# A change to a kernel

A Trainium2 kernel in raw Bass. Each change is traced through the code before it is run; then its result is given, and at the end why.

## The inputs

From the reference program:

~~~python
kernel_name = 'mk_adaln_d1_jaxref_r8_4af303'
_drawn_inputs = setup_inputs
def setup_inputs(seed: int=0):
    np.random.seed(seed)
    _w = jnp.asarray
    def _L0_attn_setup():
        import jax, jax.numpy as jnp
        import numpy as np
        D = 128
        H = 16
        HD = D // H
        EPS = 1e-06
        def _rmsnorm(x, w):
            xf = x.astype(jnp.float32)
            var = jnp.mean(xf * xf, axis=-1, keepdims=True)
            return (w * (xf * jax.lax.rsqrt(var + EPS))).astype(x.dtype)
        key = jax.random.key(seed)
        ks = jax.random.split(key, 10)
        B, N = (2, 256)
        s = 0.02
        return {'x': jax.random.normal(ks[0], (B, N, D), jnp.float32), 'Wq': jax.random.normal(ks[1], (D, D + H), jnp.float32) * s, 'bq': jnp.zeros((D + H,), jnp.float32), 'Wk': jax.random.normal(ks[2], (D, D), jnp.float32) * s, 'bk': jnp.zeros((D,), jnp.float32), 'Wv': jax.random.normal(ks[3], (D, D), jnp.float32) * s, 'bv': jnp.zeros((D,), jnp.float32), 'Wo': jax.random.normal(ks[4], (D, D), jnp.float32) * s, 'bo': jnp.zeros((D,), jnp.float32), 'qn_w': jnp.ones((HD,), jnp.float32), 'kn_w': jnp.ones((HD,), jnp.float32)}
    _L0_attn_in = _L0_attn_setup()
    def _L0_ffn_setup():
        import jax, jax.numpy as jnp
        import numpy as np
        TOP_K = 2
        key = jax.random.key(seed)
        k1, k2, k3 = jax.random.split(key, 3)
        B, S, H, E, D = (4, 128, 128, 32, 128)
        x = jax.random.normal(k1, (B, S, H), dtype=jnp.float32)
        router_w = jax.random.normal(k2, (E, H), dtype=jnp.float32) * (1.0 / np.sqrt(H))
        bound = float(np.sqrt(6.0 / ((1.0 + 0.01 ** 2) * H)))
        expert_weights = jax.random.uniform(k3, (E, H, D), dtype=jnp.float32, minval=-bound, maxval=bound)
        return {'x': x, 'router_w': router_w, 'expert_weights': expert_weights}
    _L0_ffn_in = _L0_ffn_setup()
    _L0_c = _w((lambda *s: np.random.randn(*s).astype(np.float32) * 0.05)(32, 128))
    _L0_wmod = _w((lambda *s: np.random.randn(*s).astype(np.float32) * 0.05)(128, 6 * 128) * 128 ** (-0.5))
    _d = {'L0_attn_x': _L0_attn_in['x'], 'L0_attn_Wq': _L0_attn_in['Wq'], 'L0_attn_bq': _L0_attn_in['bq'], 'L0_attn_Wk': _L0_attn_in['Wk'], 'L0_attn_bk': _L0_attn_in['bk'], 'L0_attn_Wv': _L0_attn_in['Wv'], 'L0_attn_bv': _L0_attn_in['bv'], 'L0_attn_Wo': _L0_attn_in['Wo'], 'L0_attn_bo': _L0_attn_in['bo'], 'L0_attn_qn_w': _L0_attn_in['qn_w'], 'L0_attn_kn_w': _L0_attn_in['kn_w'], 'L0_ffn_router_w': _L0_ffn_in['router_w'], 'L0_ffn_expert_weights': _L0_ffn_in['expert_weights'], 'L0_c': _L0_c, 'L0_wmod': _L0_wmod}
    _x0 = _d['L0_attn_x']
    _d['L0_attn_x'] = jax.random.normal(jax.random.fold_in(jax.random.key(seed), 1), (32, 256, 128), dtype=_x0.dtype)
    del _x0
    return _d
def setup_inputs(seed=0):
    import zlib
    import numpy as np
    out = dict(_drawn_inputs(seed))
    spreads = {'L0_attn_bq': (0.0, 0.8),
     'L0_attn_bk': (0.0, 2.0),
     'L0_attn_bv': (0.0, 0.8),
     'L0_attn_bo': (0.0, 0.3),
     'L0_attn_qn_w': (1.0, 0.6),
     'L0_attn_kn_w': (1.0, 0.6)}
    factors = {'L0_attn_Wq': 8.0, 'L0_attn_Wk': 8.0, 'L0_attn_Wv': 8.0, 'L0_attn_Wo': 8.0}
    for name, (base, spread) in spreads.items():
        noise = np.random.default_rng([zlib.crc32(name.encode()), seed]).standard_normal(out[name].shape)
        drawn = base * np.exp(spread * noise) if base else spread * noise
        out[name] = jnp.asarray(drawn.astype(out[name].dtype))
    for name, factor in factors.items():
        out[name] = (out[name] * factor).astype(out[name].dtype)
    return out
~~~

## The kernel

This version passes the check below. Parts that the changes do not touch are left out, as marked.

~~~python
import numpy as np
import concourse.bass as bass
import concourse.mybir as mybir
F32 = mybir.dt.float32
BF16 = mybir.dt.bfloat16
I32 = mybir.dt.int32
U32 = mybir.dt.uint32
ALU = mybir.AluOpType
ACT = mybir.ActivationFunctionType
AX = mybir.AxisListType
P = 128
NB, NT = 32, 256
TB = NT // P
H, HD = 16, 8
E, TOPK = 32, 2
TOK = NB * NT
QKVG = 3 * P + H
TERMS = (3, 2, 1)
DRAIN = NB + 3
ROWS = HD * sum(TERMS)
MROW = P - 2
GROUPS = H // 4
VW = 32
DENSE = 2
NS = NB - DENSE
QE = 8
QS = E // QE
CUTS = (0,8,16,24,30)
assert CUTS[-1] == NS
# ... lines 30 to 36 stand in the diff
MIX = 2 * TB + 1
REGION = UR + NT * max(hi - lo for lo, hi in zip(CUTS, CUTS[1:]))
ROWS_E = E * REGION
TABLE_STEPS = 10
LEADS = 8
HEADS = TB * 2 * H
# ... lines 43 to 46 left out
        self.c, self.par, self.set = c, c % 2, c % SETS
        self.lo, self.hi = CUTS[c], CUTS[c + 1]
# ... lines 49 to 56 left out
def chunk_of(n):
    return next(k for k in CHUNKS if k.lo <= n < k.hi)
LN_EPS, RMS_EPS = 1e-5, 1e-6
MEAN_SCALE = (LN_EPS / RMS_EPS / HD) ** 0.5
W_SCALE = (LN_EPS / RMS_EPS) ** 0.5
SCALE = float(HD) ** -0.5
PR = 8
# ... lines 64 to 71 stand in the diff
    for k in CHUNKS:
        k.base = g
        for local in range(k.groups):
            at = max(at, k.start)
            if len(groups.get(at, [])) == (PS if at < DRAIN else PD):
                at += 1
            if at < STEPS:
                groups.setdefault(at, []).append((k, g, local))
            else:
                behind.append((k, g, local))
            g += 1
        k.end = min(at + 1, STEPS)
# ... lines 84 to 90 stand in the diff
                n += 1
    return groups, combined, behind
GROUPS_IN, COMBINED_IN, BEHIND = schedule()
COMBINED = sum(len(ns) for ns in COMBINED_IN.values())
def groups_of(s):
    return GROUPS_IN.get(s, [])
def groups_until(g, i):
# ... lines 98 to 115 stand in the diff
    if i < LAST.lo - COMBINED:
        return COMBINED + i
    n = i - max(LAST_TURN, LAST.lo - COMBINED) + LAST.lo
    return n if n >= LAST.lo else None
# ... lines 120 to 142 left out
BANK = {"wdT": 1, "hT": 0, "qkv0": 1, "qkv1": 0, "qkT": 0, "mT": 1, "o20": 1, "o21": 0, "onT": 0, "wo": 0, "h2T": 1, "lg": 0, "rank": 1, "tab": 1}
GA, GABO, SB, CB, GB, MODS = range(6)
def build(nc, x, Wq, bq, Wk, bk, Wv, bv, Wo, bo, qn_w, kn_w, router_w, expert_w, c_in, wmod, out):
# ... lines 146 to 151 left out
    def sem(name):
        return ctx.enter_context(nc.semaphore(name))
    def dram(name, shape, dt=F32):
        return nc.dram_tensor(name, shape, dt, kind="Internal").ap()
    with ctx:
        mod_d = dram("mod_d", (NB, MODS * P))
# ... lines 158 to 160 left out
        x1_d = dram("x1_d", (NB, NT, P))
        xs_d = [dram(f"xs_d{i}", (ROWS_E, P)) for i in range(SETS)]
        ys_d = [dram(f"ys_d{k.c}", (k.units * UR, P)) for k in CHUNKS]
        ident = sb("ident", [P, P])
# ... lines 165 to 207 left out
        qkvg = sb("qkvg", [P, 2, TB, QKVG])
        sq = sb("sq", [P, TB, 2 * P])
        qn = sb("qn", [P, TB, 2 * P])
# ... lines 211 to 220 left out
        pr = sb("pr", [P, PR, TB, NT])
# ... lines 222 to 227 left out
        mod_o = sb("mod_o", [P, 2, 4, P])
# ... lines 229 to 231 left out
        h2a = sb("h2a", [P, TB, P])
        h2 = sb("h2", [P, 2, TB, P])
# ... lines 234 to 270 left out
        x1_f = sb("x1_f", [P, FB, TB, P])
        gb_f = sb("gb_f", [P, FB, P])
        yw = sb("yw", [P, TB, P])
        yc = sb("yc", [P, TB, P])
        yb = sb("yb", [P, TB, P])
        of = sb("of", [P, FB, TB, P])
        ydw = sb("ydw", [P, TB, P])
        h2Td = sb("h2Td", [P, DENSE, NT])
        maskd = sb("maskd", [P, DENSE, TB, E])
        wd = sb("wd", [P, TB, E])
        wr = sb("wr", [P, TB, E])
        wd3 = sb("wd3", [P, TB, 3, E], BF16)
        wdT = sb("wdT", [3 * E, DENSE, NT], BF16)
        ident_b = sb("ident_b", [P, P], BF16)
# ... lines 285 to 290 stand in the diff
        o_ps = ps("o_ps", [P, 512])
        misc = [ps(f"misc{i}", [P, 512]) for i in range(2)]
        ring = [t[:].rearrange("p a b -> p (a b)") for t in st_ps]
# ... lines 294 to 319 left out
        sq_d, ss_d, qn_d = (sem(n) for n in ("sq_d", "ss_d", "qn_d"))
        qkT_ps, hi_d, rest_d, mid_d, lo_d = (sem(n) for n in ("qkT_ps", "hi_d", "rest_d", "mid_d", "lo_d"))
# ... lines 322 to 326 left out
        v_d, eg_d = sem("v_d"), sem("eg_d")
        st_r, exp_d = sem("st_r"), sem("exp_d")
        pv_d, oT_d = sem("pv_d"), sem("oT_d")
# ... lines 330 to 332 left out
        x1_st = [sem(f"x1_st{i}") for i in range(2)]
        xh2_d, h2a_d, h2_d = (sem(n) for n in ("xh2_d", "h2a_d", "h2_d"))
        h2T_ps, h2T_d, lg_ps, lg_d, top_d, topi_d, dlg_d, elg_d, esum_d, rsum_d, p_d, idxa_d, oh_d, mask_d = (
            sem(n) for n in ("h2T_ps", "h2T_d", "lg_ps", "lg_d", "top_d", "topi_d", "dlg_d", "elg_d", "esum_d",
# ... lines 337 to 339 left out
        scat = [sem(f"scat{i}") for i in range(2)]
# ... lines 341 to 343 left out
        xt_ld = [sem(f"xt_ld{i}") for i in range(XB)]
        xsT_ps, xsT_d, ye_ps, ye_d = sem("xsT_ps"), sem("xsT_d"), sem("ye_ps"), sem("ye_d")
        yt_st = [sem(f"yt_st{i}") for i in range(YB)]
# ... lines 347 to 352 stand in the diff
        xn_ld, od_st = sem("xn_ld"), sem("od_st")
        out_st = [sem(f"out_st{i}") for i in range(FB)]
        def score_bank(b, h):
            return PLACE["head", b.n, h] % RINGS
        def wait(eng, s, n):
            if isinstance(n, int) and n <= 0:
                return
            eng.wait_ge(s, n)
# ... lines 361 to 368 left out
        def norm_stage(ahead, b0, b4):
            lo = 0 if b0 is not None else HEADS if ahead is not None else HEADS + TB
# ... lines 371 to 382 left out
        def of_sparse(task):
            def call(b, *which):
                if b is not None and b.n < NS:
                    task(b, *which)
            return call
        def dense_of(b):
            return b.n - NS
        def dense_rows(d):
# ... lines 391 to 396 stand in the diff
        def run(step):
            for s, *batches in steps():
                step(s, *batches)
        lead_stores = [8] * SETS
        def unit_values(engine, chunk, lo, n, most):
            return nc.values_load_multi_w_load_instructions(
                table[0:1, chunk.par, lo:lo + n], engines=[engine], min_val=0, max_val=most,
                skip_runtime_bounds_check_because="the table holds rows and columns of whole units only")[1]
        block = ctx.enter_context(nc.Block())
        @block.sync
        def _(sp):
# ... lines 408 to 418 left out
            def mod_rows(dst, s, b, lo, n):
                row = mod_d[b, lo * P:(lo + n) * P] if isinstance(b, int) else \
                    mod_d[bass.ds(b, 1), lo * P:(lo + n) * P].rearrange("o f -> (o f)")
                sp.dma_start(dst, row.partition_broadcast(P)).then_inc(s, 16)
# ... lines 423 to 436 left out
            def load_x_out(b):
                if isinstance(b.n, int) and b.n == 0:
                    sp.wait_ge(mod_st, 16)
                wait(sp, h2_d, b.n - 1)
                load_x(x_o[:, b.par], xo_ld[b.par], b.n)
                mod_rows(mod_o[:, b.par].rearrange("p a f -> p (a f)"), xo_ld[b.par], b.n, GA, 4)
            @of_batch
            def store_x1(b):
                wait(sp, x1_done, b.n + 1)
                dst = x1_d[b.n] if isinstance(b.n, int) else x1_d[bass.ds(b.n, 1)].rearrange("o t f -> (o t) f")
                sp.dma_start(dst.rearrange("(p t) f -> p t f", t=TB), x1[:, b.par]).then_inc(x1_st[b.par], 16)
# ... lines 448 to 484 left out
            def rows_complete(chunk):
                for i in range(2):
                    sp.wait_ge(scat[i], 16 * TOPK * TB * ((chunk.hi + 1 - i) // 2))
                sp.wait_ge(lead_st[chunk.set], 16 * lead_stores[chunk.set])
                sp.wait_ge(table_d, chunk.c + 1)
            def load_group(chunk, g, local):
                if local == 0:
                    rows_complete(chunk)
                wait(sp, xsT_ps, g - (XB - 1))
                rows = unit_values(mybir.EngineType.SP, chunk, local * UG, UG, ROWS_E - UR)
                for k in range(UG):
                    sp.dma_start(xs_sb[:, g % XB, k, :], xs_d[chunk.set][bass.ds(rows[k], UR), :]).then_inc(xt_ld[g % XB], 16)
            def load_groups(s):
                for group in groups_of(s):
                    load_group(*group)
            def final_loads(b):
                sp.wait_ge(x1_st[b % 2], 16 * (b // 2 + 1))
                wait(sp, of_d, b - (FB - 1))
                sp.dma_start(x1_f[:, b % FB], x1_d[b].rearrange("(p t) f -> p t f", t=TB)).then_inc(f_ld[b % FB], 16)
                mod_rows(gb_f[:, b % FB], f_ld[b % FB], b, GB, 1)
            def dense_loads(d):
                sp.wait_ge(x1_st[(NS + d) % 2], 16 * ((NS + d) // 2 + 1))
                sp.wait_ge(pv_d, GROUPS * NB)
                rows, gate = dense_rows(d)
                sp.dma_start(rows, x1_d[NS + d].rearrange("(p t) f -> p t f", t=TB)).then_inc(xn_ld, 16)
                mod_rows(gate, xn_ld, NS + d, GB, 1)
            def dense_store(d):
                sp.wait_ge(od_d, d + 1)
# ... lines 513 to 520 stand in the diff
                load_x_out(b4)
                load_heads(b2, 1)
                load_groups(s + 1)
                if s > 0:
                    load_x_norm(ahead)
                for n in combined_in(s - 2):
                    final_store(n)
                store_parts(b1)
                for n in combined_in(s):
                    final_loads(n)
# ... lines 531 to 553 stand in the diff
                sp.wait_ge(out_st[i], 16 * ((NS + FB - 1 - i) // FB))
            sp.wait_ge(od_st, 16 * DENSE)
        @block.gpsimd
        def _(gp):
# ... lines 558 to 560 left out
            nc.gpsimd.affine_select(out=ident[:], in_=ones_f[:], pattern=[[1, P]], compare_op=ALU.is_equal,
# ... lines 562 to 575 left out
            def copy_v(b):
                wait(gp, qkv_d, TB * (b.n + 1))
                wait(gp, pv_d, GROUPS * (b.n - 1))
# ... lines 579 to 634 left out
            def x_plus_bias(b):
                wait(gp, xo_ld[b.par], 32 * (b.nth + 1))
                wait(gp, x1_done, b.n)
                gp.nop(nofuse=True)
                nc.gpsimd.tensor_tensor(xga[:], x_o[:, b.par], mod_o[:, b.par, 1:2, :].broadcast_to([P, TB, P]),
                                        ALU.add).then_inc(xga_d, 1)
            @of_batch
            def scale_wo(b):
                wait(gp, xo_ld[b.par], 32 * (b.nth + 1))
                wait(gp, wo_ps, b.n - 1)
                gp.nop(nofuse=True)
                nc.gpsimd.tensor_tensor(wo_b[:, b.par], wo[:], mod_o[:, b.par, 0, :], ALU.mult).then_inc(wob_d, 1)
# ... lines 647 to 662 left out
            def less_largest(b):
                wait(gp, top_d, b.n + 1)
                wait(gp, elg_d, b.n)
                gp.nop(nofuse=True)
                nc.gpsimd.tensor_tensor(dlg[:, :, 0:E], lg[:], top[:, :, 0:1].broadcast_to([P, TB, E]), ALU.subtract).then_inc(dlg_d, 1)
                nc.gpsimd.tensor_tensor(dlg[:, :, E:E + TOPK], top[:, :, 0:TOPK], top[:, :, 0:1].broadcast_to([P, TB, TOPK]),
                                ALU.subtract).then_inc(dlg_d, 1)
            @of_batch
            def chosen(b):
                wait(gp, oh_d, b.n + 1)
                wait(gp, rank_ps, min(b.n, NS))
                gp.nop(nofuse=True)
                nc.gpsimd.tensor_tensor(mask[:] if b.n < NS else maskd[:, dense_of(b)], oh[:, 0], oh[:, 1],
                                        ALU.add).then_inc(mask_d, 1)
# ... lines 677 to 692 left out
            def keep_weights(b):
                wait(gp, rsum_d, b.n + 1)
                gp.nop(nofuse=True)
                nc.gpsimd.tensor_tensor(p_all[:, bass.ts(b.n, TOPK * TB)].rearrange("p (j t) -> p j t", t=TB),
                                        elg[:, :, E:E + TOPK].rearrange("p t j -> p j t"),
                                        rsum[:].unsqueeze(1).broadcast_to([P, TOPK, TB]), ALU.mult).then_inc(p_d, 1)
# ... lines 699 to 726 left out
            def gather_in(s, *ks):
                for n in combined_in(s):
                    gather(n, ks)
            def attention_step(s, ahead, b0, b1, b2, b3, b4, b5, b6, b7, b8):
# ... lines 731 to 748 left out
                scatter(b6, 0)
                scatter(b6, 1)
                keep_weights(b8)
                scatter(b6, 2)
                less_largest(b6)
                norm_qk(b0, 0)
                norm_qk(b0, 1)
# ... lines 756 to 764 stand in the diff
                else:
                    drain_step(s, *batches)
            run(step)
            for n in range(COMBINED, NS):
                gather(n, range(TOPK * TB))
        @block.scalar
        def _(act):
# ... lines 772 to 879 left out
            def h2_transposed(b):
                wait(act, h2T_ps, b.n + 1)
                wait(act, lg_ps, b.n)
                nc.scalar.activation(h2T[:] if b.n < NS else h2Td[:, dense_of(b)], misc[BANK["h2T"]][:, 0:NT],
                                     ACT.Copy).then_inc(h2T_d, 1)
# ... lines 885 to 901 left out
            def router_exp(b):
                wait(act, dlg_d, 2 * (b.n + 1))
                wait(act, esum_d, b.n)
                wait(act, p_d, b.n)
                nc.scalar.activation(elg[:], dlg[:], ACT.Exp).then_inc(elg_d, 1)
# ... lines 907 to 918 left out
            def group_in(s, i):
                if i < len(groups_of(s)):
                    rows_in(groups_of(s)[i][1])
            def group_back(s, i):
                if i < len(groups_of(s)):
                    rows_back(groups_of(s)[i][1])
            def group_stored(s, i):
                if i < len(groups_of(s)):
                    store_group(*groups_of(s)[i])
            def attention_step(s, ahead, b0, b1, b2, b3, b4, b5, b6, b7, b8):
# ... lines 929 to 961 left out
                h2_transposed(b5)
                norms_seed(ahead, b0, b4)
                if s == 0:
                    act.wait_ge(first_ps, 5)
                    nc.scalar.activation(rwT[:], mx_ps[0][:].rearrange("p a b -> p (a b)")[:, 0:E], ACT.Copy).then_inc(rwT_done, 1)
                router_exp(b7)
# ... lines 968 to 994 stand in the diff
                    attention_step(s, *batches)
                else:
                    drain_step(s, *batches)
            run(step)
            rows_in(BEHIND[0][1])
            for i, (chunk, g, local) in enumerate(BEHIND):
                if i + 1 < len(BEHIND):
# ... lines 1002 to 1007 stand in the diff
            v.memset(eps[:, 0:1], LN_EPS).then_inc(dve_const, 1)
            v.memset(eps[:, 1:2], RMS_EPS).then_inc(dve_const, 1)
            v.memset(k_aug[1][:].bitcast(F32), 0.0).then_inc(k1_zero, 1)
            dve.wait_ge(silu, 1)
            v.tensor_scalar(sgn[:], sc[:], 1.0, None, ALU.add).then_inc(silu, 1)
# ... lines 1013 to 1015 left out
            v.tensor_tensor(sc[:], c_sb[:], mag[:], ALU.mult).then_inc(silu, 1)
            @of_norms
            def norms_stats(k, part, ahead, b0, b4):
                if ahead is not None:
                    wait(dve, xp_ld[ahead.par], 16 * (ahead.nth + 1))
# ... lines 1021 to 1028 left out
            def norms_aggregate(k, part, ahead, b0, b4):
                wait(dve, st_d, k + 1)
                dve.nop(nofuse=True)
                for t in range(TB if ahead is None else 0, TB if b4 is None else 2 * TB):
                    ins = v.bn_aggr(mv[:, :, HEADS + t], st[:, t])
                ins.then_inc(mv_d, 1)
# ... lines 1035 to 1152 left out
            def logits_out(b):
                wait(dve, lg_ps, b.n + 1)
                wait(dve, dlg_d, 2 * b.n)
                v.tensor_copy(lg[:].rearrange("p t e -> p (t e)"), misc[BANK["lg"]][:, 0:TB * E]).then_inc(lg_d, 1)
            @of_batch
            def top_logits(b):
                wait(dve, lg_d, b.n + 1)
                dve.nop(nofuse=True)
                for t in range(TB):
                    ins = v.max(top[:, t], lg[:, t])
                ins.then_inc(top_d, 1)
            @of_batch
            def top_experts(b):
                wait(dve, top_d, b.n + 1)
                wait(dve, idxa_d, min(b.n, NS))
                dve.nop(nofuse=True)
                for t in range(TB):
                    ins = v.max_index(topi[:, t], top[:, t], lg[:, t])
                ins.then_inc(topi_d, 1)
            @of_batch
            def one_hot(b):
                wait(dve, topi_d, b.n + 1)
                wait(dve, mask_d, b.n)
                wait(dve, ohr_d, min(b.n, NS))
                v.tensor_tensor(oh[:], iota_e[:].unsqueeze(1).unsqueeze(1).broadcast_to([P, TOPK, TB, E]),
                                topi[:, :, 0:TOPK].rearrange("p t j -> p j t").unsqueeze(3).broadcast_to([P, TOPK, TB, E]),
                                ALU.is_equal).then_inc(oh_d, 1)
            @of_batch
            def router_sum(b):
                wait(dve, elg_d, b.n + 1)
                v.tensor_reduce(esum[:], elg[:, :, 0:E], AX.X, ALU.add).then_inc(esum_d, 1)
            @of_batch
            def router_inverse(b):
                wait(dve, esum_d, b.n + 1)
                wait(dve, p_d, b.n)
                v.reciprocal(rsum[:], esum[:]).then_inc(rsum_d, 1)
# ... lines 1189 to 1243 left out
            def table_out(s):
                for chunk in CHUNKS:
                    if s == chunk.table_at:
                        dve.wait_ge(tab_ps, chunk.c + 1)
                        v.tensor_copy(table[0:1, chunk.par, :], misc[BANK["tab"]][0:1, 0:2 * P]).then_inc(table_d, 1)
# ... lines 1249 to 1269 left out
            def quarter(u):
# ... lines 1271 to 1274 left out
                wait(dve, h2T_d, NS + d + 1)
                wait(dve, yd_ps, u - 1)
                for j in range(4):
                    dve.wait_ge(wb_ps, 4 * u + j + 1)
                    v.tensor_tensor(hw[u % 2][:, 2 * j * NT:2 * (j + 1) * NT].rearrange("p (e t) -> p e t", t=NT),
                                    misc[j % 2][:].rearrange("p (e t) -> p e t", t=NT),
                                    h2Td[:, d].unsqueeze(1).broadcast_to([P, 2, NT]), ALU.mult).then_inc(hw_d, 1)
            def dense_out(d):
                wait(dve, yd_ps, QS * (d + 1))
                dve.wait_ge(xn_ld, 32 * DENSE)
                rows, gate = dense_rows(d)
                for t in range(TB):
                    ins = v.tensor_tensor(ydw[:, t], dense_bank[t][:, 0:P], gate, ALU.mult)
                ins.then_inc(yd_d, 1)
                wait(dve, yd_d, d + 1)
                v.tensor_tensor(rows, rows, ydw[:], ALU.add).then_inc(od_d, 1)
            def dense(u):
# ... lines 1292 to 1300 stand in the diff
            def combine(b):
# ... lines 1302 to 1308 stand in the diff
                for t in range(TB):
                    pair = b * (TOPK * TB) + TB + t
                    wait(dve, mix_d, MIX * b + t + 1)
# ... lines 1312 to 1321 stand in the diff
                max_head(b2, 5)
                top_experts(b6)
                table_in(s, 0)
                max_head(b2, 6)
                table_in(s, 1)
                rest_part(b1)
# ... lines 1328 to 1376 left out
            def x_plus_bias(b):
                wait(dve, xo_ld[b.par], 32 * (b.nth + 1))
                wait(dve, x1_done, b.n)
                dve.wait_ge(xga_d, b.n)
                v.tensor_tensor(xga[:], x_o[:, b.par], mod_o[:, b.par, 1:2, :].broadcast_to([P, TB, P]),
                                ALU.add).then_inc(xga_d, 1)
            @of_batch
            def scale_wo(b):
                wait(dve, xo_ld[b.par], 32 * (b.nth + 1))
                wait(dve, wo_ps, b.n - 1)
                dve.wait_ge(wob_d, b.n)
                v.tensor_tensor(wo_b[:, b.par], wo[:], mod_o[:, b.par, 0, :], ALU.mult).then_inc(wob_d, 1)
            @of_batch
            def scale_ln2(b):
                wait(dve, xh2_d, b.n + 1)
                wait(dve, h2_d, b.n)
                dve.wait_ge(h2a_d, b.n)
                v.tensor_tensor(h2a[:], xh2[:], mod_o[:, b.par, 3:4, :].broadcast_to([P, TB, P]), ALU.mult).then_inc(h2a_d, 1)
# ... lines 1395 to 1404 stand in the diff
                wait(dve, elg_d, b.n)
                dve.wait_ge(dlg_d, 2 * b.n)
                v.tensor_tensor(dlg[:, :, 0:E], lg[:], top[:, :, 0:1].broadcast_to([P, TB, E]), ALU.subtract).then_inc(dlg_d, 1)
                v.tensor_tensor(dlg[:, :, E:E + TOPK], top[:, :, 0:TOPK], top[:, :, 0:1].broadcast_to([P, TB, TOPK]),
                                ALU.subtract).then_inc(dlg_d, 1)
            @of_batch
            def chosen(b):
                wait(dve, oh_d, b.n + 1)
                wait(dve, rank_ps, min(b.n, NS))
                dve.wait_ge(mask_d, b.n)
                v.tensor_tensor(mask[:] if b.n < NS else maskd[:, dense_of(b)], oh[:, 0], oh[:, 1],
                                ALU.add).then_inc(mask_d, 1)
            @of_sparse
            def chosen_ranks(b):
# ... lines 1419 to 1421 left out
                v.tensor_tensor(ohr[:].rearrange("p j t e -> p j (t e)"), oh[:].rearrange("p j t e -> p j (t e)"),
                                rk[:].rearrange("p t e -> p (t e)").unsqueeze(1).broadcast_to([P, TOPK, TB * E]),
                                ALU.mult).then_inc(ohr_d, 1)
            @of_sparse
            def keep_index(b):
                wait(dve, topi_d, b.n + 1)
                dve.wait_ge(idxa_d, b.n)
                v.tensor_copy(idx_all[:, bass.ts(b.n, TOPK * TB)].rearrange("p (j t) -> p j t", t=TB),
                              topi[:, :, 0:TOPK].rearrange("p t j -> p j t")).then_inc(idxa_d, 1)
            @of_batch
            def keep_weights(b):
                wait(dve, rsum_d, b.n + 1)
                dve.wait_ge(p_d, b.n)
                if b.n >= NS:
# ... lines 1436 to 1438 left out
                    v.tensor_tensor(wd[:], elg[:, :, 0:E], rsum[:].unsqueeze(2).broadcast_to([P, TB, E]),
                                    ALU.mult).then_inc(p_d, 1)
                    wait(dve, p_d, b.n + 1)
                    v.tensor_tensor(wd[:], wd[:], maskd[:, d], ALU.mult).then_inc(wd_done, 1)
# ... lines 1443 to 1451 left out
                v.tensor_tensor(p_all[:, bass.ts(b.n, TOPK * TB)].rearrange("p (j t) -> p j t", t=TB),
                                elg[:, :, E:E + TOPK].rearrange("p t j -> p j t"),
                                rsum[:].unsqueeze(1).broadcast_to([P, TOPK, TB]), ALU.mult).then_inc(p_d, 1)
            @of_sparse
            def keep_slot(b):
                wait(dve, slot_d, b.n + 1)
                dve.wait_ge(slota_d, b.n)
                v.tensor_copy(slot_all[:, bass.ts(b.n, TOPK * TB)], slot[:, b.par]).then_inc(slota_d, 1)
# ... lines 1460 to 1505 stand in the diff
                else:
                    drain_step(s, *batches)
            run(step)
            def turn(i):
                if i < 4:
                    look_up(LAST, i)
                for u in quarters_at(i):
# ... lines 1513 to 1521 stand in the diff
        @block.tensor
        def _(pe):
            t_ = nc.tensor
            pe.wait_ge(gp_const, 4)
            pe.wait_ge(silu, 4)
            t_.transpose(misc[0][:, 0:NB], sc[:], ident[0:NB, 0:NB]).then_inc(first_ps, 1)
            pe.wait_ge(cT_done, 1)
            pe.wait_ge(wm_ld, 16)
            for k in range(2):
                last = t_.matmul(misc[1][:, k * NB:(k + 1) * NB], wm[:, k * P:(k + 1) * P], cT[:], start=True, stop=True)
            last.then_inc(first_ps, 1)
            pe.wait_ge(w_ld, 16 * 8)
            pe.wait_ge(saT_d, 1)
            t_.matmul(st_ps[0][0:NB].rearrange("p a b -> p (a b)")[:, 0:QKVG], saT[:], wqkv[:], start=True, stop=True).then_inc(first_ps, 1)
# ... lines 1536 to 1545 left out
            def take(item, b):
                bank = BANK[item]
# ... lines 1548 to 1552 left out
            def transpose_h1(b):
                wait(pe, xh1_d, b.n + 1)
                bank = take("hT", b)
                for t in range(TB):
                    last = t_.transpose(bank[:, t * P:(t + 1) * P], xh1[:, t], ident[:])
# ... lines 1558 to 1621 left out
            def probs_v(b, g):
# ... lines 1623 to 1627 left out
                for kc in range(TB):
                    for j in range(4):
                        h = 4 * g + j
                        last = t_.matmul(o_ps[32 * j:32 * j + VW, 0:NT], v_aug[b.par][:, kc, h, :],
                                         pr[:, h % PR, kc, :], start=(kc == 0), stop=(kc == TB - 1))
                last.then_inc(pv_d, 1)
            @of_batch
            def transpose_out(b, qc):
                wait(pe, oT_d, GROUPS * (b.n + 1))
                bank = take(f"o2{qc}", b)
                for g in range(GROUPS):
                    last = t_.transpose(bank[:, g * P:(g + 1) * P], oT[:, g, qc * P:(qc + 1) * P], ident[:])
                last.then_inc(o2_ps, 1)
            @of_batch
            def transpose_on(b):
                wait(pe, on_d, TB * (b.n + 1))
                bank = take("onT", b)
                for qc in range(TB):
                    last = t_.transpose(bank[:, qc * P:(qc + 1) * P], on[:, qc], ident[:])
                last.then_inc(onT_ps, 1)
            @of_batch
            def project_out(b):
                wait(pe, onT_d, b.n + 1)
                wait(pe, wob_d, b.n + 1)
                bank = take("wo", b)
                for qc in range(TB):
                    last = t_.matmul(bank[:, qc * P:(qc + 1) * P], onT[:, qc * P:(qc + 1) * P], wo_b[:, b.par], start=True, stop=True)
                last.then_inc(wo_ps, 1)
            @of_batch
            def transpose_h2(b):
# ... lines 1658 to 1664 stand in the diff
                wait(pe, h2T_d, b.n + 1)
                bank = take("lg", b)
                turned = h2T if b.n < NS else h2Td[:, dense_of(b)]
                for t in range(TB):
                    last = t_.matmul(bank[:, t * E:(t + 1) * E], turned[:, t * P:(t + 1) * P], rwT[:], start=True, stop=True)
                last.then_inc(lg_ps, 1)
            @of_sparse
            def count_before(b):
                wait(pe, mask_d, b.n + 1)
                bank = take("rank", b)
# ... lines 1675 to 1682 left out
            def turn_weights(b):
                if b.n >= NS:
# ... lines 1685 to 1687 left out
                    bank = take("wdT", b)
                    for t in range(TB):
                        last = t_.matmul(bank[0:3 * E, t * P:(t + 1) * P], wd3[:, t].rearrange("p a e -> p (a e)"), ident_b[:],
                                         start=True, stop=True)
                    last.then_inc(wdT_ps, 1)
            def quarter(u):
                d, done = u // QS, u - 1
                for j in range(4):
                    if u < DENSE * QS:
# ... lines 1697 to 1702 left out
                        for k in range(2):
                            e = QE * (u % QS) + 2 * j + k
                            last = t_.matmul(misc[m % 2][:, k * NT:(k + 1) * NT], sel[0:3 * E].rearrange("p h t -> p (h t)")[:, e * P:(e + 1) * P],
                                             wdT[:, d], start=True, stop=True)
                        last.then_inc(wb_ps, 1)
                    if done >= 0:
                        if j == 0:
                            pe.wait_ge(hw_d, 4 * u)
                            if done % QS == 0:
                                pe.wait_ge(oT_d, GROUPS * NB)
# ... lines 1713 to 1715 left out
                                wait(pe, yd_d, done // QS)
                            pe.nop(nofuse=True)
                        t = j // 2
                        for k in range(4 * (j % 2), 4 * (j % 2) + 4):
                            e = QE * (done % QS) + k
                            last = t_.matmul(dense_bank[t][:, 0:P], hw[done % 2][:, k * NT + t * P:k * NT + (t + 1) * P],
# ... lines 1722 to 1730 stand in the diff
                        pe.wait_ge(tab, TABLE_STEPS * (chunk.c + 1))
                        bank = take("tab", chunk)
                        for k in range(2):
                            last = t_.matmul(bank[0:1, k * P:(k + 1) * P], ucol[:, k:k + 1], ident[:], start=True, stop=True)
                        last.then_inc(tab_ps, 1)
            def rows_turned(g):
                pe.wait_ge(xt_ld[g % XB], 16 * UG * (g // XB + 1))
# ... lines 1738 to 1744 left out
                for k in range(UG):
                    last = t_.transpose(in_bank(g)[:, k * P:(k + 1) * P], xs_sb[:, g % XB, k, :], ident[:])
                last.then_inc(xsT_ps, 1)
            def rows_times_expert(chunk, g, local):
# ... lines 1749 to 1752 left out
                else:
                    pe.wait_ge(mx_d, H * NB)
                    pe.wait_ge(oT_d, GROUPS * NB)
# ... lines 1756 to 1758 left out
                for k in range(UG):
                    last = t_.matmul(out_bank(g)[:, k * P:(k + 1) * P], xsT[g % XB][:, k * P:(k + 1) * P],
                                     we[:, bass.ds(columns[k], P)], start=True, stop=True)
                last.then_inc(ye_ps, 1)
            def expert_rows(s, i):
                if i < len(groups_of(s)):
                    if s == INNER[0].start and i == 0:
                        pe.wait_ge(we_ld, 16)
                    rows_turned(groups_of(s)[i][1])
            def expert_out(s, i):
                if i < len(groups_of(s)):
                    pe.wait_ge(table_d, groups_of(s)[i][0].c + 1)
                    rows_times_expert(*groups_of(s)[i])
            def attention_step(s, ahead, b0, b1, b2, b3, b4, b5, b6, b7, b8):
# ... lines 1773 to 1821 left out
                logits(b5)
                scores_k(b2, 1)
                scores_k(b2, 2)
                table_turned(s)
                transpose_out(b3, 0)
                scores_q(b1, 4)
# ... lines 1828 to 1850 stand in the diff
                else:
                    drain_step(s, *batches)
            run(step)
            pe.wait_ge(table_d, LAST.c + 1)
            rows_turned(BEHIND[0][1])
            def turn(i):
# ... lines 1857 to 1867 left out
def kernel(**inputs):
# ... lines 1869 to 1872 left out
    for name in _INS:
        a = np.ascontiguousarray(inputs[name])
        arrays[f"in_{name}"] = a
        args.append(nc.dram_tensor(f"in_{name}", a.shape, mybir.dt.from_np(a.dtype), kind="ExternalInput").ap())
    args.append(nc.dram_tensor("out_x", (NB, NT, P), F32, kind="ExternalOutput").ap())
# ... lines 1878 to 1880 left out
~~~

## The check

Each version is built for the chip and then run in the instruction-level simulator with its race detector on. The run must end, and the outputs must be finite and agree with the reference within bounds. A version can fail by a data race, a semaphore race, a deadlock, NaN or inf, wrong values, a read of memory that it has not written, or a refusal by the build. The simulator fills memory that was never written with NaN and refuses most reads of bytes that still belong to an earlier tile.

## Change 1, to the kernel above

~~~diff
--- before.py
+++ after.py
@@ -30,7 +30,7 @@
 SETS = 3
 UR = P
 UG = 4
-PS, PD = 2, 3
+PS, PD = 2, 2
 XB = 4
 YB = 4
 FB = 4
@@ -64,8 +64,7 @@
 DEPTH = 9
 LAG = 5
 INNER, LAST = CHUNKS[:-1], CHUNKS[-1]
-DENSE_FROM = 40
-QTURN = 1
+QTURN = 4
 STEPS = NB + DEPTH - 1
 def schedule():
     groups, g, at, behind = {}, 0, 0, []
@@ -84,7 +83,7 @@
     combined, n = {}, 0
     for s in range(STEPS):
         combined[s] = []
-        for _ in range(1 if s < DRAIN else 2):
+        for _ in range(0 if s == STEPS - 1 else 1):
             ready = chunk_of(n).end + (s < DRAIN) if n < LAST.lo else STEPS
             if s >= ready:
                 combined[s].append(n)
@@ -98,18 +97,16 @@
     return (g - i + XB - 1) // XB
 def combined_in(s):
     return COMBINED_IN.get(s, [])
-def quarters_of(s):
-    lo = 3 * (s - DENSE_FROM)
-    return [u for u in range(lo, lo + 3) if 0 <= u < DENSE * QS]
-FIRST_BEHIND = min(max(3 * (STEPS - DENSE_FROM), 0), DENSE * QS)
 TURN_GROUPS, TURN_QUARTERS = 3, 1
 LAST_TURN = -(-len(BEHIND) // TURN_GROUPS)
 TURNS = max(LAST_TURN, LAST.lo - COMBINED) + LAST.hi - LAST.lo + 1
+LATE = NS - COMBINED
+LATE_BUNCH = 4
 def groups_at(i):
     return BEHIND[TURN_GROUPS * i:TURN_GROUPS * (i + 1)] if i >= 0 else []
 def quarters_at(i):
-    lo = FIRST_BEHIND + TURN_QUARTERS * (i - QTURN)
-    return [u for u in range(lo, lo + TURN_QUARTERS) if FIRST_BEHIND <= u < DENSE * QS]
+    lo = TURN_QUARTERS * (i - QTURN)
+    return [u for u in range(lo, lo + TURN_QUARTERS) if 0 <= u < DENSE * QS]
 def combined_at(i):
     if not 0 <= i < TURNS - 1:
         return None
@@ -285,6 +282,7 @@
         own = sb("own", [3 * E, E], BF16)
         sel = k_aug[0]
         hw = [q_aug[i][:].rearrange("p h t -> p (h t)").bitcast(F32) for i in range(2)]
+        h2d = sq[:].rearrange("p t f -> p (t f)").rearrange("p (d t f) -> p d t f", d=DENSE, f=P)
         x1_n = [v_aug[i][:].rearrange("p t h w -> p (t h w)") for i in range(2)]
         st_ps = [ps(f"st_ps{i}", [P, TB, NT]) for i in range(3)]
         mx_ps = [ps(f"mx_ps{i}", [P, TB, NT]) for i in range(2)]
@@ -347,6 +345,7 @@
         look = sem("look")
         yg_ld = [sem(f"yg_ld{i}") for i in range(FB)]
         f_ld = [sem(f"f_ld{i}") for i in range(FB)]
+        late_ld = [sem(f"late_ld{i}") for i in range(-(-LATE // LATE_BUNCH))]
         mix_d, of_d = sem("mix_d"), sem("of_d")
         wd_done, wdT_ps, wdT_done, sel_d, wb_ps = sem("wd_done"), sem("wdT_ps"), sem("wdT_done"), sem("sel_d"), sem("wb_ps")
         hw_d, yd_ps, yd_d, od_d = sem("hw_d"), sem("yd_ps"), sem("yd_d"), sem("od_d")
@@ -391,6 +390,16 @@
             at = (d % 2) * 3 * P
             return (x1_n[d // 2][:, at:at + TB * P].rearrange("p (t f) -> p t f", f=P),
                     x1_n[d // 2][:, at + TB * P:at + 3 * P])
+        def h2_of(b):
+            return h2[:, b.par] if b.n < NS else h2d[:, dense_of(b)]
+        def late_rows(n):
+            return pr[:].rearrange("p a t k -> p (a t k)")[:, (n - COMBINED) * TB * P:(n - COMBINED + 1) * TB * P].rearrange(
+                "p (t f) -> p t f", f=P)
+        def late_gate(n):
+            i, room = n - COMBINED, 2 * TB * QKVG // P
+            if i < room:
+                return qkvg[:].rearrange("p b t f -> p (b t f)")[:, i * P:(i + 1) * P]
+            return qn[:].rearrange("p t f -> p (t f)")[:, (i - room) * P:(i - room + 1) * P]
         def past_first(task, b):
             if b is not None and not (isinstance(b.n, int) and b.n == 0):
                 task(b)
@@ -513,8 +522,9 @@
                 sp.dma_start(out[NS + d].rearrange("(p t) f -> p t f", t=TB), dense_rows(d)[0]).then_inc(od_st, 16)
             def final_store(b):
                 sp.wait_ge(of_d, b + 1)
-                sp.dma_start(out[b].rearrange("(p t) f -> p t f", t=TB), of[:, b % FB]).then_inc(out_st[b % FB], 16)
-            def step(s, ahead, b0, b1, b2, b3, b4, b5, b6, b7, b8):
+                sp.dma_start(out[b].rearrange("(p t) f -> p t f", t=TB),
+                             of[:, b % FB] if b < COMBINED else late_rows(b)).then_inc(out_st[b % FB], 16)
+            def attention_step(s, ahead, b0, b1, b2, b3, b4, b5, b6, b7, b8):
                 if s == 0:
                     load_x_norm(ahead)
                 load_bias(b0)
@@ -531,23 +541,26 @@
                 load_heads(b1, 0)
                 store_x1(b4)
                 load_max_rows(b2)
-                if s == STEPS - 2:
-                    for d in range(DENSE):
-                        dense_loads(d)
+            def drain_step(s, ahead, b0, b1, b2, b3, b4, b5, b6, b7, b8):
+                load_x_out(b4)
+                load_groups(s + 1)
+                for n in combined_in(s):
+                    final_loads(n)
+                store_x1(b4)
+                for n in combined_in(s - 2):
+                    final_store(n)
+            def step(s, *batches):
+                if s < DRAIN:
+                    attention_step(s, *batches)
+                else:
+                    drain_step(s, *batches)
             run(step)
-            def turn(i, unsaved):
-                if combined_at(i + 1) is not None:
-                    final_loads(combined_at(i + 1))
-                    unsaved.append(combined_at(i + 1))
-                if len(unsaved) > (FB if combined_at(i + 1) is not None else 0):
-                    final_store(unsaved.pop(0))
-            for group in BEHIND[:XB]:
+            for group in BEHIND:
                 load_group(*group)
-            unsaved = [*combined_in(STEPS - 2), *combined_in(STEPS - 1)]
-            for i in range(-1, TURNS + FB):
-                turn(i, unsaved)
-                for group in BEHIND[XB + 2 * (i + 1):XB + 2 * (i + 2)]:
-                    load_group(*group)
+            for d in range(DENSE):
+                dense_loads(d)
+            for n in (*combined_in(STEPS - 2), *combined_in(STEPS - 1), *range(COMBINED, NS)):
+                final_store(n)
             for d in range(DENSE):
                 dense_store(d)
             for i in range(FB):
@@ -756,9 +769,10 @@
             def drain_step(s, ahead, b0, b1, b2, b3, b4, b5, b6, b7, b8):
                 if s == DRAIN:
                     scatter(b7, 3)
+                    gather_in(s, 0, 1)
                 for k in range(TOPK * TB):
                     scatter(b6, k)
-                gather_in(s, 0, 1, 2, 3)
+                gather_in(s, *((2, 3) if s == DRAIN else range(TOPK * TB)))
             def step(s, *batches):
                 if s < DRAIN:
                     attention_step(s, *batches)
@@ -968,27 +982,38 @@
                 out_transposed(b3, 3)
                 exp_head(b2, 0)
                 exp_head(b2, 1)
+            def late_loads(j):
+                if j == 0:
+                    act.wait_ge(pv_d, GROUPS * NB)
+                    act.wait_ge(v_d, NB)
+                    act.wait_ge(qkT_ps, NB)
+                for n in range(COMBINED + LATE_BUNCH * j, min(COMBINED + LATE_BUNCH * (j + 1), NS)):
+                    act.wait_ge(x1_st[n % 2], 16 * (n // 2 + 1))
+                    act.dma_start(late_rows(n), x1_d[n].rearrange("(p t) f -> p t f", t=TB)).then_inc(late_ld[j], 16)
+                    act.dma_start(late_gate(n), mod_d[n, GB * P:(GB + 1) * P].partition_broadcast(P)).then_inc(late_ld[j], 16)
             def drain_step(s, ahead, b0, b1, b2, b3, b4, b5, b6, b7, b8):
                 ln2_normalise(b5)
-                group_in(s, 0)
                 if s == DRAIN:
                     group_back(s - 1, 1)
                     group_stored(s - 1, 1)
+                router_exp(b7)
+                group_in(s, 0)
                 on_transposed(b4)
-                group_in(s, 1)
-                h2_transposed(b5)
-                router_exp(b7)
-                group_back(s, 0)
+                if s == DRAIN:
+                    group_back(s, 0)
+                    h2_transposed(b5)
+                else:
+                    h2_transposed(b5)
+                    group_back(s, 0)
+                group_stored(s, 0)
                 norms_log(ahead, b0, b4)
                 norms_seed(ahead, b0, b4)
-                group_stored(s, 0)
-                group_in(s, 2)
+                group_in(s, 1)
                 group_back(s, 1)
                 group_stored(s, 1)
-                group_back(s, 2)
-                group_stored(s, 2)
-                if s == DRAIN + 1:
+                if s == DRAIN + 2:
                     selectors()
+                    late_loads(0)
                 weights_turned(b8)
             def step(s, *batches):
                 if s < DRAIN:
@@ -1002,6 +1027,8 @@
                     rows_in(g + 1)
                 rows_back(g)
                 store_group(chunk, g, local)
+                if i % 3 == 0 and 0 < LATE_BUNCH * (i // 3 + 1) < LATE:
+                    late_loads(i // 3 + 1)
         @block.vector
         def _(dve):
             v = nc.vector
@@ -1292,9 +1319,6 @@
                 if u > QS and u % QS == 1:
                     dense_out(u // QS - 1)
                 quarter(u)
-            def quarter_in(s, i):
-                if i < len(quarters_of(s)):
-                    dense(quarters_of(s)[i])
             def combine_in(s, i):
                 if i < len(combined_in(s)):
                     combine(combined_in(s)[i])
@@ -1302,7 +1326,14 @@
                 i = b % FB
                 wait(dve, p_d, b + 1)
                 wait(dve, yg_ld[i], 64 * (b // FB + 1))
-                wait(dve, f_ld[i], 32 * (b // FB + 1))
+                late = b >= COMBINED
+                x1_b = late_rows(b) if late else x1_f[:, i]
+                gate = late_gate(b) if late else gb_f[:, i]
+                if late:
+                    j = (b - COMBINED) // LATE_BUNCH
+                    dve.wait_ge(late_ld[j], 32 * min(LATE_BUNCH, LATE - LATE_BUNCH * j))
+                else:
+                    wait(dve, f_ld[i], 32 * (b // FB + 1))
                 for t in range(TB):
                     pair = b * (TOPK * TB) + t
                     v.tensor_scalar(yw[:, t], yg[:, i, t], p_all[:, pair:pair + 1], None, ALU.mult).then_inc(mix_d, 1)
@@ -1312,10 +1343,11 @@
                     v.scalar_tensor_tensor(yc[:, t], yg[:, i, TB + t], p_all[:, pair:pair + 1], yw[:, t],
                                            ALU.mult, ALU.add).then_inc(mix_d, 1)
                 wait(dve, mix_d, MIX * b + 2 * TB)
-                v.tensor_tensor(yb[:], yc[:], gb_f[:, i].unsqueeze(1).broadcast_to([P, TB, P]), ALU.mult).then_inc(mix_d, 1)
+                v.tensor_tensor(yb[:], yc[:], gate.unsqueeze(1).broadcast_to([P, TB, P]), ALU.mult).then_inc(mix_d, 1)
                 wait(dve, mix_d, MIX * (b + 1))
-                wait(dve, out_st[i], 16 * (b // FB))
-                v.tensor_tensor(of[:, i], yb[:], x1_f[:, i], ALU.add).then_inc(of_d, 1)
+                if not late:
+                    wait(dve, out_st[i], 16 * (b // FB))
+                v.tensor_tensor(x1_b if late else of[:, i], yb[:], x1_b, ALU.add).then_inc(of_d, 1)
             def attention_step(s, ahead, b0, b1, b2, b3, b4, b5, b6, b7, b8):
                 max_head(b2, 4)
                 top_logits(b6)
@@ -1395,10 +1427,13 @@
             @of_batch
             def shift_ln2(b):
                 wait(dve, h2a_d, b.n + 1)
-                wait(dve, scat[b.par], 64 * min(b.nth, (NS + 1 - b.par) // 2))
-                wait(dve, h2T_ps, b.n - 1)
+                if b.n < NS:
+                    wait(dve, scat[b.par], 64 * b.nth)
+                    wait(dve, h2T_ps, b.n - 1)
+                else:
+                    dve.wait_ge(ss_d, NB)
                 dve.wait_ge(h2_d, b.n)
-                v.tensor_tensor(h2[:, b.par], h2a[:], mod_o[:, b.par, 2:3, :].broadcast_to([P, TB, P]), ALU.add).then_inc(h2_d, 1)
+                v.tensor_tensor(h2_of(b), h2a[:], mod_o[:, b.par, 2:3, :].broadcast_to([P, TB, P]), ALU.add).then_inc(h2_d, 1)
             @of_batch
             def less_largest(b):
                 wait(dve, top_d, b.n + 1)
@@ -1460,46 +1495,43 @@
             def drain_step(s, ahead, b0, b1, b2, b3, b4, b5, b6, b7, b8):
                 if s == DRAIN:
                     keep_slot(b7)
-                table_out(s)
+                scale_wo(b4)
+                top_logits(b6)
+                top_experts(b6)
+                one_hot(b6)
+                chosen(b6)
                 for qc in range(TB):
                     denominator(b4, qc)
                 factor(b4)
                 for qc in range(TB):
                     gated_out(b4, qc)
-                top_logits(b6)
+                table_out(s)
                 scale_ln2(b5)
                 shift_ln2(b5)
-                top_experts(b6)
-                one_hot(b6)
-                chosen(b6)
-                router_sum(b8)
-                scale_wo(b4)
-                router_inverse(b8)
-                keep_weights(b8)
-                x_plus_bias(b4)
-                quarter_in(s, 0)
-                combine_in(s - 1, 0)
                 ranks(b6)
                 add_counts(b6)
                 chosen_ranks(b6)
                 slot_number(b6)
+                x_plus_bias(b4)
+                less_largest(b6)
                 residual(b4)
+                norms_stats(ahead, b0, b4)
+                norms_aggregate(ahead, b0, b4)
                 for k in range(TABLE_STEPS):
                     table_in(s, k)
-                norms_stats(ahead, b0, b4)
-                norms_aggregate(ahead, b0, b4)
-                less_largest(b6)
-                logits_out(b5)
+                router_sum(b8)
+                router_inverse(b8)
+                keep_weights(b8)
                 norms_newton_a(ahead, b0, b4)
                 norms_newton_b(ahead, b0, b4)
                 norms_newton_c(ahead, b0, b4)
                 norms_shift(ahead, b0, b4)
+                logits_out(b5)
                 keep_index(b6)
                 keep_slot(b6)
                 look_up_in(s)
-                quarter_in(s, 1)
-                combine_in(s - 1, 1)
-                quarter_in(s, 2)
+                if s <= DRAIN + 1:
+                    combine_in(s - 1, 0)
             def step(s, *batches):
                 if s < DRAIN:
                     attention_step(s, *batches)
@@ -1513,9 +1545,8 @@
                     dense(u)
                 if combined_at(i) is not None:
                     combine(combined_at(i))
-            for at in (STEPS - 1,):
-                for n in combined_in(at):
-                    combine(n)
+            for at in range(DRAIN + 1, STEPS):
+                combine_in(at, 0)
             for i in range(TURNS):
                 turn(i)
             dense_out(DENSE - 1)
@@ -1658,7 +1689,7 @@
                 wait(pe, h2_d, b.n + 1)
                 bank = take("h2T", b)
                 for t in range(TB):
-                    last = t_.transpose(bank[:, t * P:(t + 1) * P], h2[:, b.par, t], ident[:])
+                    last = t_.transpose(bank[:, t * P:(t + 1) * P], h2_of(b)[:, t], ident[:])
                 last.then_inc(h2T_ps, 1)
             @of_batch
             def logits(b):
@@ -1722,9 +1753,6 @@
                                              we[:, e * P:(e + 1) * P], start=(e == 0), stop=(e == E - 1))
                 if done >= 0:
                     last.then_inc(yd_ps, 1)
-            def quarter_in(s, i):
-                if i < len(quarters_of(s)):
-                    quarter(quarters_of(s)[i])
             def table_turned(s):
                 for chunk in CHUNKS:
                     if s == chunk.table_at:
@@ -1828,23 +1856,22 @@
             def drain_step(s, ahead, b0, b1, b2, b3, b4, b5, b6, b7, b8):
                 if s == DRAIN:
                     expert_out(s - 1, 1)
-                table_turned(s)
                 transpose_out(b4, 1)
                 expert_rows(s, 0)
+                count_before(b6)
+                table_turned(s)
                 transpose_on(b4)
-                count_before(b6)
+                if s == DRAIN:
+                    expert_out(s, 0)
+                    transpose_h2(b5)
+                else:
+                    transpose_h2(b5)
+                    expert_out(s, 0)
+                project_out(b4)
+                logits(b5)
                 expert_rows(s, 1)
-                transpose_h2(b5)
-                project_out(b4)
-                expert_out(s, 0)
-                logits(b5)
-                quarter_in(s, 0)
-                expert_rows(s, 2)
                 expert_out(s, 1)
-                expert_out(s, 2)
-                quarter_in(s, 1)
                 turn_weights(b8)
-                quarter_in(s, 2)
             def step(s, *batches):
                 if s < DRAIN:
                     attention_step(s, *batches)
~~~

### Trace

1. The diff, hunk by hunk.
 - `PD` goes 3 to 2. `DENSE_FROM`, `quarters_of` and `FIRST_BEHIND` go, and `QTURN` becomes 4.
 - `schedule` combines at most one batch per step and none at step 39.
 - `LATE` and `LATE_BUNCH` are new, and `quarters_at` is rebased.
 - New views: `h2d` over `sq`, `late_rows` over `pr`, `late_gate` over `qkvg` and `qn`. New semaphores: `late_ld`.
 - SP: a separate `drain_step`; late batches are stored from `late_rows`; `BEHIND` loads and `dense_loads` come after the run.
 - GpSimd: gathers split at `DRAIN`.
 - ScalarE: `late_loads`; `router_exp(b7)` moves up, ahead of `on_transposed(b4)`.
 - VectorE: `combine` takes late operands, `shift_ln2` writes `h2_of(b)`, and `drain_step` is reordered.
 - TensorE: `transpose_h2` reads `h2_of(b)`, and `drain_step` is reordered.

2. Step numbers. `STEPS = 32 + 8 = 40` and `DRAIN = 35`. `steps()` is left out, but nine stages over 32 batches in 40 steps give b_k = s − k. At s = 35: b4 = 31, b5 = 30, b6 = 29, b7 = 28, b8 = 27. In steps up to 34, GpSimd calls `keep_weights(b8)`, so it has covered batches 0 to 26.

3. Do the removed quarter calls matter? The old `quarters_of(s)` starts at `3 * (s - 40)`, which is negative for every s below 40, with every u below zero. Nothing was run there, so the removal drops no instruction.

4. Do the late operands fit? The chunk starts are left out. If chunk 0 starts at step 16 with 16 groups, its end is 24 and combining runs from step 25 to 38, so `COMBINED` = 14 and `LATE` = 16. `pr` holds 8·2·256 = 4096 floats, which is 16 rows of 256. `qkvg` holds 1600 floats, so `room` = 12, and `qn` holds four more. That is an exact fit, on an inferred start.

5. Are `pr`, `qkvg` and `qn` free when `late_loads` writes them, from s = 37 on? `act.wait_ge(pv_d, GROUPS * NB)` follows the last PE read of `pr`. That PE work depends on the values and the q/k products of batch 31, and on ScalarE's `exp_head` calls of batch 31, issued after its `gate_exp`, so it lies behind the reads of `qkvg` and `qn`. The count `32 * min(LATE_BUNCH, ...)` equals 128, which is eight DMAs of 16, the full increment the Trainium skill's DMA page asks for. These loads are ordered on the printed lines.

6. Is `h2d` safe? It is 2·2·128 = 512 floats, the size of `sq`. Only batches 30 and 31 use it, at s = 35 and 36, behind `dve.wait_ge(ss_d, NB)`. `transpose_h2` waits on `h2_d` and reads the same name. No reader of an old copy was found.

7. VectorE order at s = 35, from the new lines: `scale_wo(31)`, `top_logits(29)`, `top_experts(29)`, `one_hot(29)`, `chosen(29)`, denominators, factor and `gated_out` of 31, `table_out`, `scale_ln2(30)`, `shift_ln2(30)`, `ranks(29)` to `slot_number(29)`, `x_plus_bias(31)`, `less_largest(29)`, `residual(31)`, the norm statistics, `table_in`, and only then `router_sum(27)`, `router_inverse(27)`, `keep_weights(27)`. The old order had those three before `less_largest`.

8. Can `less_largest(29)` start? It has `wait(dve, elg_d, b.n)`, so `elg_d` must reach 29. `router_exp` adds one per batch, `nc.scalar.activation(elg[:], dlg[:], ACT.Exp).then_inc(elg_d, 1)`. Batches 0 to 27 give 28, and the 29th increment is that of `router_exp(28)`, which is `router_exp(b7)` at s = 35.

9. Can `router_exp(28)` start? It waits for `dlg_d` at 2·29 = 58, which `less_largest(28)` on GpSimd gave in step 34. It also has `wait(act, esum_d, b.n)` and `wait(act, p_d, b.n)`, so both must reach 28. `p_d` gains one per sparse batch in `keep_weights`. Batches 0 to 26 give 27, and the 28th increment is `keep_weights(27)`.

10. Who runs `keep_weights(27)`? Batch 27 is b8 only at s = 35. The GpSimd `drain_step` holds only scatters and gathers, so it is the VectorE call, listed after `less_largest(29)`. That queue is strict FIFO in the skill, and the semaphore wait of `less_largest` stands in front of it.

11. The cycle: VectorE `less_largest(29)` waits for ScalarE `router_exp(28)`, which waits for VectorE `keep_weights(27)`, which is queued behind `less_largest(29)`. No other printed line raises `p_d` or `elg_d`. Could an offset in the left-out `steps()` break this? Only consecutive b6, b7, b8 are needed, and the counts of the waits themselves assume that.

12. Did the old order have it? There VectorE ran `router_sum(27)`, `router_inverse(27)` and `keep_weights(27)` before `less_largest(29)`. `router_sum(27)` needs `elg_d` at 28, met in step 34. So `p_d` reached 28, `router_exp(28)` ran, and `less_largest(29)` was released. The old lines have no cycle here.

13. A second loop of the same kind: ScalarE now has `router_exp(28)` ahead of `on_transposed(31)`. `project_out(31)` waits for `onT_d`, and `residual(31)` by its place consumes that product, again before `keep_weights(27)`. The body of `residual` is left out, so this one is only likely.

14. The remaining places. SP's `final_store(11)` at s = 38 waits for `of_d` at 12, given after the VectorE run; the groups of step 39 are loaded before it in that SP step, so this holds nothing up. The bank order in `take` is left out and cannot be judged.

15. Weighing. The memory reuse closes on `pv_d`, `ss_d` and `late_ld`. The cycle of step 11 does not depend on timing: every schedule reaches it at the first drain step, before any late operand is touched. The forecast is that VectorE and ScalarE wait on each other for ever at step 35.

Verdict before the run: it deadlocks (chance of passing: 3 in 100).

### Result

The version deadlocked.

~~~text
DeadlockException: Deadlock detected!
simulate(): machine quiescent with 5 timeline(s) still parked — deadlock:
  Core 0: DVE waits for ACT, ACT waits for DVE.
  Core 0: DVE is stuck at I-14347 (EventSemaphore, just before kernel.py:1442): elg_d (Sem190) is 28 and must be >= 29. ACT I-9891 (Activation, kernel.py:920) would add 1, but comes 1 instruction after I-9890, where ACT is stuck; 3 more instructions would add to it.
  Core 0: ACT is stuck at I-9890 (EventSemaphore, just before kernel.py:920): esum_d (Sem191) is 27 and must be >= 28. DVE I-14386 (TensorReduce, kernel.py:1210) would add 1, but comes 23 instructions after I-14347, where DVE is stuck; 4 more instructions would add to it.
  Core 0: SP is stuck at I-2464 (DMACopy, kernel.py:456): x1_done (Sem177) is 31 and must be >= 32. DVE I-14354 (TensorTensor, kernel.py:1177) would add 1, but comes 5 instructions after I-14347, where DVE is stuck.
  Core 0: PL is stuck at I-6069 (EventSemaphore, just before kernel.py:737): mix_d (Sem236) is 45 and must be >= 49. DVE I-14414 (TensorScalarPtr, kernel.py:1339) would add 1, but comes 40 instructions after I-14347, where DVE is stuck; 104 more instructions would add to it.
  Core 0: PE is stuck at I-23903 (EventSemaphore, just before kernel.py:1788): xsT_d (Sem216) is 38 and must be >= 39. ACT I-9894 (Activation, kernel.py:924) would add 1, but comes 3 instructions after I-9890, where ACT is stuck; 23 more instructions would add to it.
~~~

## Trying a fix

Step 11 found this cycle: DVE stands in `less_largest(29)` at `elg_d` 28 of 29, ACT in `router_exp(28)` at `esum_d` 27 of 28. The three router calls must precede `less_largest(b6)`; placing them there also precedes `residual(b4)`, covering step 13's likely loop.

~~~diff
--- before.py
+++ after.py
@@ -1514,4 +1514,7 @@
                 slot_number(b6)
                 x_plus_bias(b4)
+                router_sum(b8)
+                router_inverse(b8)
+                keep_weights(b8)
                 less_largest(b6)
                 residual(b4)
@@ -1520,7 +1523,4 @@
                 for k in range(TABLE_STEPS):
                     table_in(s, k)
-                router_sum(b8)
-                router_inverse(b8)
-                keep_weights(b8)
                 norms_newton_a(ahead, b0, b4)
                 norms_newton_b(ahead, b0, b4)
~~~

`router_sum(27)` needs only `elg_d` 28, already reached. `esum_d` and `p_d` then reach 28, ACT runs `router_exp(28)`, and `less_largest(29)` gets its 29. Step 36 repeats this one batch later. No count or buffer changes. The remaining risk is a second fault behind the first: the late operands, `BEHIND` and the dense turns have not run yet, and several waits there are left out. A pass is more likely than not. Chance of passing: 72 in 100.

The patched version passed the check.

The run confirms that the new order ends the cycle and that the late loads, `BEHIND` and the dense turns complete in the simulator; the patched version was not run on a chip. The patch cures the fault with no added wait. It gives up the change's later place for the three router calls; its other moves stay. That step 13's likely loop was real is not proven, as no run tested it alone.

## Why change 1 failed

The deciding rule is in-order issue with blocking waits: a call that raises a semaphore must not stand behind a call, on the same queue, that needs that increment by way of another engine. The order comes from the Trainium skill's PSUM page, which calls the ScalarE and VectorE queues strict FIFO. Before the change, the order of the calls alone protected these lines. A chip running these waits would hang too (not run).

The trace in hindsight. Steps 7 to 11 decided it, with the right cause. Step 11's link through `keep_weights(27)` holds; the message shows ScalarE one wait earlier, at `esum_d`, which `router_sum(27)` raises, and step 9 had both waits. Step 11 is too wide in "No other printed line raises `p_d` or `elg_d`": GpSimd's `keep_weights` raises `p_d`, but only through batch 26.

Step 13's likely second loop, through `residual(31)`, was not reached in the failing run. The patched version keeps `router_exp` before `on_transposed` but runs the router calls before `residual`, so it lacks that loop.

Step 4's chunk start was a guess, and step 14 left `take` open; `mix_d` at 45, nine batches of 5, fits the guess. The passing run supports steps 5 and 6 in the simulator. Step 5's "on the printed lines" goes too far, as the calls that read `qkvg` and `qn` stand in left-out lines. Step 14's "holds nothing up" is too wide as well: the loads of `BEHIND` stand behind `final_store(11)` on SP and wait with it, though the passing run shows no deadlock from that.

To carry over. When a change reorders calls within one engine's step, list each call's waits with real batch numbers, and check that no call that raises a semaphore sits behind a call on its queue that needs that increment, directly or by way of other engines.
